# A change to a kernel

A Trainium2 kernel in Tile. Each change is traced through the code before it is run; then its result is given, and at the end why.

## The kernel

This version passes the check below. Parts that the changes do not touch are left out, as marked.

~~~python
from contextlib import ExitStack
import concourse.bass as bass
import concourse.tile as tile
from concourse import mybir
from concourse.bass import ds
from concourse._compat import with_exitstack
F32 = mybir.dt.float32
F16 = mybir.dt.float16
BF16 = mybir.dt.bfloat16
I32 = mybir.dt.int32
U32 = mybir.dt.uint32
U16 = mybir.dt.uint16
# ... lines 13 to 16 left out
PSUM = bass.MemoryType.PSUM
DRAM = bass.MemoryType.DRAM
N, D, P, NT = 625, 512, 125, 5
KC = D // 128
HALVES = ((0, 313), (313, 312))
EDGES = 10000
EC = EDGES // P
CAP = 32
EPS = 1e-5
NEG = -3.0e38
FAR = -1.0e30
HEADS = 8
STEPS = 25
BLOCKS = N // STEPS
# ... lines 31 to 37 stand in the diff
        self.tc, self.nc, self.ins, self.out = tc, tc.nc, ins, out
        nc = tc.nc
        pool = lambda name, bufs, **k: stack.enter_context(tc.tile_pool(name=name, bufs=bufs, **k))
        self.keep = pool("keep", 1)
        self.dram = pool("scratch", 1, space=DRAM)
        self.stack = stack
        self.open_mid("right")
        part = self.keep.tile([128, 1], F32, name="part")
        nc.gpsimd.iota(part, pattern=[[0, 1]], base=0, channel_multiplier=1,
                       allow_small_or_imprecise_dtypes=True)
        self.ident = self.keep.tile([128, 128], F32, name="ident")
        nc.vector.tensor_scalar(self.ident, self.iota[:, :128], part, None, op0=ALU.is_equal)
        self.ones = self.keep.tile([128, 128], F32, name="ones")
        nc.vector.memset(self.ones, 1.0)
        self.graph = {
            k: self.dram.tile([P, NT, N], F32, name=f"graph_{k}") for k in ("weighted", "mean", "sym")
        }
    def open_mid(self, side):
# ... lines 56 to 61 left out
        self.nc.gpsimd.iota(self.iota, pattern=[[1, N]], base=0, channel_multiplier=0,
                            allow_small_or_imprecise_dtypes=True)
        self.x = mid.tile([P, NT, D], F32, name="x")
    def weight(self, src, a, behind=None):
# ... lines 66 to 69 left out
        self.nc.sync.dma_start(v, src)
        return v
    def row_bcast(self, pool, src, n, name, bufs=None):
        t = pool.tile([128, n], F32, name=name, **({"bufs": bufs} if bufs else {}))
        self.nc.scalar.dma_start(t, bass.AP(tensor=src.tensor, offset=src.offset, ap=[[0, 128], [1, n]]))
        return t
    def columns(self, pool, ps, src, n, name):
        rows = self.small.tile([128, 128], F32, name="rows")
        self.nc.scalar.dma_start(rows[:n], src)
        return self.flip(pool, ps, rows, n, name)
    def flip(self, pool, ps, rows, n, name):
        pt = ps.tile([128, 512], F32, name="pt")
        self.nc.tensor.transpose(pt[:, :n], rows[:n], self.ident[:n, :n])
# ... lines 83 to 85 left out
    def rsqrt(self, out, v, shape):
# ... lines 87 to 92 left out
        nc.vector.tensor_scalar(s, s, -0.5, 1.5, op0=ALU.mult, op1=ALU.add)
# ... lines 94 to 111 left out
    def layernorm(self, dst, src, g=None, b=None, st=None):
        nc = self.nc
        mv = self.small.tile([P, NT, 2], F32, name="ln_mv")
        if st is None:
            st = self.small.tile([P, NT, 6], F32, name="ln_st")
            for t in range(NT):
                nc.vector.bn_stats(st[:, t], src[:, t])
# ... lines 119 to 124 left out
        for t in range(NT):
            if g is None:
                nc.vector.tensor_scalar(dst[:, t], src[:, t], mv[:, t, 0:1], r[:, t:t + 1],
                                        op0=ALU.subtract, op1=ALU.mult)
            else:
                nc.vector.scalar_tensor_tensor(dst[:, t], src[:, t], mv[:, t, 0:1], g[:P], op0=ALU.subtract, op1=ALU.mult)
                nc.vector.scalar_tensor_tensor(dst[:, t], dst[:, t], r[:, t:t + 1], b[:P], op0=ALU.mult, op1=ALU.add)
    def feature_major(self, ps, dst, src, copy=None):
        nc = self.nc
        for t in range(NT):
            pt = ps.tile([128, 512], F32, name="pt")
# ... lines 136 to 138 left out
            to, of = dst[:, :, t * P:(t + 1) * P], pt[:, :KC * P].rearrange("p (k n) -> p k n", k=KC)
            copy(to, of) if copy else self.copy(t, to, of)
    def copy(self, turn, dst, src):
        if turn % 2:
            self.nc.scalar.copy(dst, src)
        else:
            self.nc.vector.tensor_copy(dst, src)
    def top8(self, values, n, pool):
        nc = self.nc
        mx = pool.tile([P, n, 8], F32, name="top_v")
# ... lines 149 to 171 left out
    def aggregate_T(self, ps, dst, m, h):
        for f in range(KC):
            for i, (n0, w) in enumerate(HALVES):
                pa = ps.tile([128, 512], F32, name="pa")
# ... lines 176 to 189 left out
    def attention(self, qT, kT, v, wo, scale, topk, finish):
        nc, tc = self.nc, self.tc
        PAIRS = HEADS // 2
        turns = [(t, c) for t in range(NT) for c in range(PAIRS)]
        with ExitStack() as st:
            E = st.enter_context
            work = E(tc.tile_pool(name="att", bufs=2))
# ... lines 197 to 201 left out
            state = {}
# ... lines 203 to 247 left out
            def transposes(i, x):
                if not x:
                    state[i] = state[i], work.tile([P, 2, NT, P], F32, name="pT")
# ... lines 251 to 256 left out
                if x:
                    dst, src = pT[:, :, 4], rest_o[:P, :256].rearrange("p (x n) -> p x n", x=2)[:, :, :P]
# ... lines 259 to 262 left out
            def pv(i):
                t, c = turns[i]
                _, pT = state.pop(i)
                if c == 0:
                    state["oT"] = work.tile([128, PAIRS, P], F32, name="oT")
# ... lines 268 to 289 left out
            for i in range(n + 3):
                late = state.pop("late", None)
# ... lines 292 to 306 left out
def graph_and_L0_gnn(C):
    nc, tc, I = C.nc, C.tc, C.ins
    W0, W1 = 512, N - 512
    with ExitStack() as st:
        E = st.enter_context
        pool = E(tc.tile_pool(name="g", bufs=1))
        T = lambda shape, name, dtype=F32: pool.tile(shape, dtype, name=name)
# ... lines 314 to 343 left out
        late = T([P, EC], "late")
# ... lines 345 to 457 left out
        ps = E(tc.tile_pool(name="g_ps2", bufs=3, space=PSUM))
# ... lines 459 to 465 left out
        def targets(n0, w_):
            pr = ps.tile([128, 512], F32, name="pt")
# ... lines 468 to 482 left out
        def source_row(t):
# ... lines 484 to 487 left out
            pr = ps.tile([128, 512], F32, name="pt")
# ... lines 489 to 500 left out
            pt = ps.tile([128, 512], F32, name="pt")
# ... lines 502 to 505 left out
            ph = ps.tile([128, 512], F32, name="pt")
            C.linear(ph[:P], xT, t, w)
            nc.vector.tensor_add(h[:, t], ph[:P], bias[:P])
        C.stats = C.small.tile([P, NT, 6], F32, name="ln_st")
        def layer(t):
            po = ps.tile([128, 512], F32, name="pt")
# ... lines 512 to 538 left out
def L0_ffn(C):
    nc, tc, I = C.nc, C.tc, C.ins
    E8, FF = 8, 2048
    W = lambda name: I["L0_ffn_" + name]
    C.ahead = C.stack.enter_context(ExitStack())
    ahead = C.ahead.enter_context(tc.tile_pool(name="ahead", bufs=1))
    with ExitStack() as st:
# ... lines 546 to 550 left out
        loaded = {}
        def load(upto):
            for key in parts[len(loaded):upto]:
                e, q, n = key
                src = W(n)[e, :, q * 512:(q + 1) * 512] if n == "W1" else W(n)[e, q * 512:(q + 1) * 512, :]
# ... lines 556 to 563 left out
        C.layernorm(xn, C.x, st=C.stats)
# ... lines 565 to 612 left out
        sel = pool.tile([P, NT, E8], F32, name="sel")
        late = pool.tile([P, NT], F32, name="late")
        most = pool.tile([1, 1], I32, name="most")
        with ExitStack() as st2:
            E2 = st2.enter_context
            rpool = E2(tc.tile_pool(name="a_r", bufs=1))
            R = lambda shape, name: rpool.tile(shape, F32, name=name)
# ... lines 620 to 627 left out
            to = rpool.tile([P, NT], U32, name="to")
# ... lines 629 to 641 left out
            G = rpool.tile([P, NT, E8 * SLOTS], BF16, name="G")
# ... lines 643 to 646 left out
            oh, rank, base = (R([P, NT, E8], k) for k in ("oh", "rank", "base"))
            with tc.tile_pool(name="a_ps3", bufs=2, space=PSUM) as ps, tc.tile_pool(name="a_at", bufs=1) as work:
# ... lines 649 to 652 left out
                pg = ps.tile([P, NT, E8], F32, name="pg", bufs=1)
                for t in range(NT):
                    C.linear(pg[:, t], tT, t, gw)
                pr = pool.tile([P, NT, E8], F32, name="probs")
                nc.vector.tensor_tensor(pr, pg, gb[:P, None, :].to_broadcast([P, NT, E8]), ALU.add)
                mx = pool.tile([P, NT], F32, name="gmax")
# ... lines 659 to 704 left out
                    pt = ps.tile([128, 512], F32, name="pt")
# ... lines 706 to 709 left out
                    pt = ps.tile([128, 512], F32, name="pt")
# ... lines 711 to 716 left out
            work = E2(tc.tile_pool(name="a_work", bufs=2))
            ps_h = E2(tc.tile_pool(name="a_ps_h", bufs=2, space=PSUM))
            ps_y = E2(tc.tile_pool(name="a_ps_y", bufs=1, space=PSUM))
            ps_o = E2(tc.tile_pool(name="a_ps_o", bufs=1, space=PSUM))
            acc = [ps_o.tile([P, D], F32, name=f"eo{t}") for t in range(NT)]
            state = {}
            yt = work.tile([P, NT, D], F32, name="yt", bufs=1)
            gt = R([128, N], "gt")
# ... lines 725 to 738 left out
            def second(e, q):
                load(parts.index((e, q, "W2")) + 1 + RING)
                hid, w2 = state[e, q], loaded[e, q, "W2"]
                if q == 0:
                    state[e] = ps_y.tile([128, D], F32, name="y")
# ... lines 744 to 780 left out
def L0_late(C, pool, tT, sel):
    nc, tc = C.nc, C.tc
    E8 = 8
    W = lambda name: C.ins["L0_ffn_" + name]
# ... lines 785 to 793 left out
                pt = ps.tile([128, 512], F32, name="pt")
# ... lines 795 to 825 left out
    nc, tc, I = C.nc, C.tc, C.ins
# ... lines 827 to 829 left out
        ps = E(tc.tile_pool(name="b_ps", bufs=2, space=PSUM))
# ... lines 831 to 851 left out
def L1_ffn(C):
    nc, tc, I = C.nc, C.tc, C.ins
    G, EX, NG = 4, 8, 5
    ALL, AT = G * EX, 10
    W = lambda name: I["L1_ffn_" + name]
    with ExitStack() as st:
        E = st.enter_context
        pool = E(tc.tile_pool(name="c", bufs=1))
        R = lambda shape, name: pool.tile(shape, F32, name=name)
        ring = E(tc.tile_pool(name="c_w", bufs=RING))
        parts = [(g, q, n) for g in range(G) for q in range(2) for n in ("W1", "W2")]
        loaded = {}
        def load(upto):
            for key in parts[len(loaded):upto]:
                g, q, n = key
                w = ring.tile([128, 4, 512], F32, name="ring")
                src = W(n)[g, 4 * q:4 * q + 4]
# ... lines 869 to 881 left out
        C.gate_w = C.small.tile([128, KC, 4], F32, name="gate_w", bufs=1)
# ... lines 883 to 890 left out
        lg = pool.tile([P, NT, NG, EX], F32, name="lg")
# ... lines 892 to 904 left out
        before = R([P, P], "before")
# ... lines 906 to 915 left out
        to = pool.tile([P, 4, NT], U32, name="to")
# ... lines 917 to 923 left out
        with tc.tile_pool(name="c_ps", bufs=2, space=PSUM) as ps, tc.tile_pool(name="c_x", bufs=1) as xpool:
# ... lines 925 to 930 left out
            for t in range(NT):
                pg = ps.tile([P, G], F32, name="pg", bufs=1)
# ... lines 933 to 959 left out
            ohs, rank, base = (R1([P, NT, ALL], k) for k in ("ohs", "rank", "base"))
# ... lines 961 to 1010 left out
                pt = ps.tile([128, 512], F32, name="pt")
                nc.tensor.transpose(pt[:, :P], wide[:, t].rearrange("p g e -> p (g e)"), C.ident[:P, :P])
                C.copy(t, gT[:, t * P:(t + 1) * P], pt[:, :P])
            late, lj, slot = R([P, 4, NT], "late"), R([P, 2, NT], "lj"), R([P, 4, NT], "slot")
# ... lines 1015 to 1031 left out
        work = E(tc.tile_pool(name="c_work", bufs=3))
        ps_t = E(tc.tile_pool(name="c_ps_t", bufs=2, space=PSUM))
        ps_h = E(tc.tile_pool(name="c_ps_h", bufs=2, space=PSUM))
        ps_y = E(tc.tile_pool(name="c_ps_y", bufs=2, space=PSUM))
# ... lines 1036 to 1040 left out
            po = ps_g.tile([P, D], F32, name="pg")
# ... lines 1042 to 1049 left out
        state = {}
        def places(e):
            pt = ps_t.tile([128, KC, SLOTS], F32, name="pt")
            rows = fetched.pop(e).rearrange("s (p k) -> s k p", k=KC)
            for k in range(KC):
                nc.tensor.transpose(pt[:, k], rows[:, k], C.ident[:SLOTS, :SLOTS])
            state[e] = work.tile([128, KC, SLOTS], F32, name="xg", bufs=2)
# ... lines 1057 to 1059 left out
        def first(e):
# ... lines 1061 to 1066 left out
            state[e] = work.tile([128, SLOTS], F32, name="hid")
# ... lines 1068 to 1076 left out
        rows = {}
        def take(j):
            rows[j] = [work.tile([P, NT, D], F32, name=f"r{i}", bufs=1) for i in range(2)]
# ... lines 1080 to 1100 left out
                gain = ps_g.tile([P, D], F32, name="pg")
# ... lines 1102 to 1123 left out
def L1_late(C, zT, tf, ss, b1, made):
    nc, tc = C.nc, C.tc
    G, EX = 4, 8
    W = lambda name: C.ins["L1_ffn_" + name]
    with ExitStack() as st:
        E = st.enter_context
        pool = E(tc.tile_pool(name="cl", bufs=1))
# ... lines 1131 to 1139 left out
        for g in range(G):
            nc.vector.memset(out, 0.0)
            for ex in range(EX):
# ... lines 1143 to 1147 left out
                for n0, w in HALVES:
# ... lines 1149 to 1151 left out
                for t in range(NT):
                    po = ps_o.tile([P, D], F32, name="po")
                    nc.tensor.matmul(po, hid[:, t * P:(t + 1) * P], w2, start=True, stop=True)
                    nc.vector.scalar_tensor_tensor(out[:, t], po, gate[:, t, g, ex:ex + 1], out[:, t], op0=ALU.mult, op1=ALU.add)
            C.by_parts(made[g * N:(g + 1) * N].rearrange("(t p) d -> p t d", p=P), out)
def L2_gnn(C):
    nc, tc, I = C.nc, C.tc, C.ins
    EX = 4
    W = lambda name: I["L2_gnn_" + name]
    with ExitStack() as st:
# ... lines 1162 to 1168 left out
        with tc.tile_pool(name="d_ps", bufs=2, space=PSUM) as ps:
# ... lines 1170 to 1172 left out
            pg = ps.tile([P, NT, EX], F32, name="pg")
            for t in range(NT):
                C.linear(pg[:, t], xT, t, gw)
            pr = pool.tile([P, NT, 8], F32, name="probs")
            nc.vector.memset(pr, -1.0)
            p4 = pool.tile([P, NT, EX], F32, name="p4")
            nc.vector.tensor_tensor(p4, pg, gb[:P, None, :].to_broadcast([P, NT, EX]), ALU.add)
            mx = pool.tile([P, NT], F32, name="gmax")
            nc.vector.reduce_max(mx, p4, axis=AX.X)
            nc.vector.tensor_tensor(p4, p4, mx[:, :, None].to_broadcast([P, NT, EX]), ALU.subtract)
            nc.scalar.activation(p4, p4, AF.Exp)
            nc.vector.reduce_sum(mx, p4, axis=AX.X)
            nc.vector.reciprocal(mx, mx)
            nc.vector.tensor_tensor(pr[:, :, :EX], p4, mx[:, :, None].to_broadcast([P, NT, EX]), ALU.mult)
            tv, tf = C.top8(pr, NT, pool)
# ... lines 1188 to 1194 left out
        work = E(tc.tile_pool(name="d_work", bufs=2))
        ps_h = E(tc.tile_pool(name="d_ps_h", bufs=3, space=PSUM))
        ps_o = E(tc.tile_pool(name="d_ps_o", bufs=4, space=PSUM))
        for e in range(EX):
            wl, wr = (C.weight(W(n)[e, 0].rearrange("(k p) n -> p k n", p=128), KC) for n in ("Wl", "Wr"))
            hT = work.tile([128, KC, N], F32, name="hT")
            for c in range(KC):
                for n0, w in HALVES:
# ... lines 1203 to 1205 left out
                    nc.scalar.activation(hT[:, c, n0:n0 + w], ph[:, :w], AF.Relu,
# ... lines 1207 to 1210 left out
            for t in range(NT):
                po = ps_o.tile([P, D], F32, name="po")
                C.linear(po, hT, t, wl)
                C.copy(t, hw[:, t], po)
            for t in range(NT):
                po = ps_o.tile([P, D], F32, name="po")
                C.linear(po, hT, t, wr, stop=False)
# ... lines 1218 to 1223 left out
                else:
                    nc.vector.tensor_add(C.x[:, t], C.x[:, t], y)
                    C.seen(t)
def L2_ffn(C):
    nc, tc, I = C.nc, C.tc, C.ins
    S = 4
    W = lambda name: I["L2_ffn_" + name]
# ... lines 1231 to 1237 stand in the diff
        kept = [px.tile([P, D], F32, name=f"x{t}") for t in range(NT - 1)]
        st1 = E(ExitStack())
        pool = st1.enter_context(tc.tile_pool(name="e", bufs=1))
        wp = [pool.tile([128, KC, 3, 4, 3, 128], BF16, name=f"wp{e}") for e in range(S)]
        def load_whh(dst, e, g, s0, n):
            q = ORDER[g]
            nc.sync.dma_start(dst, W("WhhT")[:, e, s0:s0 + n, q * D:(q + 1) * D])
        def split(raw, e, g, s0, s):
            part = lambda i: wp[e][:, s0 + s, i, :, g].rearrange("p j (u r) -> p u j r", r=32)
            left = raw[:, s].rearrange("p (u j r) -> p u j r", u=4, j=4)
            if g == 2:
                nc.vector.tensor_scalar_mul(raw[:, s], raw[:, s], 2.0)
            nc.scalar.copy(part(0), left)
            nc.vector.tensor_tensor(left, left, part(0), ALU.subtract)
            nc.scalar.copy(part(1), left)
            nc.vector.tensor_tensor(part(2), left, part(1), ALU.subtract)
        halves = [(e, g, s0) for e in range(S) for g in range(3) for s0 in (0, 2)]
        with ExitStack() as st2:
            E2 = st2.enter_context
            p2 = E2(tc.tile_pool(name="e_in", bufs=1))
            xT = p2.tile([128, KC, N], F32, name="xT")
            x4d = C.dram.tile([P, D], F32, name="x4d")
            with tc.tile_pool(name="e_ps", bufs=2, space=PSUM) as ps:
                for t in range(NT - 1):
                    nc.scalar.copy(kept[t], C.x[:, t])
# ... lines 1263 to 1269 left out
            pgt = E2(tc.tile_pool(name="e_gt", bufs=2))
            st3 = E2(ExitStack())
            ps = st3.enter_context(tc.tile_pool(name="e_ps1", bufs=2, space=PSUM))
            wx = p2.tile([128, KC, 8], F32, name="wx")
            nc.scalar.dma_start(wx, W("WselT")[:, 8:12])
            wsel = pool.tile([128, 2, 4, 8], F32, name="wsel")
            nc.scalar.dma_start(wsel.rearrange("p a s e -> p (a s) e"), W("WselT")[:, 0:8])
            near = p2.tile([128, 2, 4, S], BF16, name="near")
            nc.vector.tensor_scalar_mul(near, wsel[:, :, :, :S], 0.5)
            nc.vector.tensor_scalar_mul(wsel[:, 1], wsel[:, 1], 0.5)
            b = praw.tile([64, 2, 128], F32, name="raw")
# ... lines 1281 to 1291 stand in the diff
            for n0, n in HALVES:
                pt = ps.tile([128, 512], F32, name="pt")
                for k in range(KC):
                    nc.tensor.matmul(pt[:S, :n], wx[:, k, :S], xT[:, k, n0:n0 + n], start=k == 0, stop=k == KC - 1)
                nc.vector.tensor_copy(rows[:, 1 + n0:1 + n0 + n], pt[:S, :n])
            nc.vector.scalar_tensor_tensor(less, rows[:, :N], -KEPT, rows[:, 1:], op0=ALU.mult, op1=ALU.add)
            spread = praw.tile([S, 128], F32, name="raw")
            nc.gpsimd.memset(spread, 0.0)
# ... lines 1300 to 1307 stand in the diff
                nc.vector.tensor_copy(drive[:, n0:n0 + n], pt[:, :n])
            pt = ps.tile([128, 512], F32, name="pt")
            nc.tensor.transpose(pt[:, :64], b[:, 0], C.ident[:64, :64])
            bias = p2.tile([128, 64], F32, name="bias")
# ... lines 1312 to 1323 stand in the diff
            def load(upto):
                while len(ahead) < upto:
                    turn = len(ahead)
                    if turn < 4 * S:
                        q = ORDER[TURNS[turn % 4]]
                        ahead.append(C.weight(W("WihT")[turn // 4, :, q * 512:(q + 1) * 512].rearrange("(k p) n -> p k n", p=128), KC))
                    else:
                        e = turn - 4 * S
                        wo[e] = C.weights.tile([128, 2048], F32, name="w").rearrange("p (k n) -> p k n", k=KC)
                        load_whh(wo[e], e, 3, 0, KC)
                        ahead.append(None)
            cell = p2.tile([128, N, 4], BF16, name="cell")
            def driven(g, gt, n0, n):
                c, x = cell[:, n0:n0 + n], gt[:, :n]
# ... lines 1338 to 1343 left out
                if g == 2:
                    nc.vector.scalar_tensor_tensor(c, c, 1.0, x, op0=ALU.add, op1=ALU.mult)
                else:
                    nc.vector.scalar_tensor_tensor(c, x, 1.0, c, op0=ALU.add, op1=ALU.mult)
            def share(e, i, n0, n):
                pg = ps.tile([128, 512], F32, name="pg")
                at = slice(32 * e, 32 * e + S)
                n = min(n, N - 1 - n0)
                for s in range(4):
                    nc.tensor.matmul(pg[at, :n], near[:, i, s], cell[:, n0:n0 + n, s], start=s == 0, stop=s == 3)
# ... lines 1354 to 1368 stand in the diff
                for r, g in enumerate(TURNS):
                    q = ORDER[g]
                    turn = e * 4 + r
                    w = ahead[turn]
                    pieces = []
                    for half in halves[turn * 2:turn * 2 + 2]:
# ... lines 1375 to 1378 left out
                    for n0, n in HALVES:
                        gt = pgt.tile([128, HALVES[0][1], 4], F32, name="gt")
                        for s in range(4):
                            pg = ps.tile([128, 512], F32, name="pg")
                            for k in range(KC):
                                nc.tensor.matmul(pg[:, :n], w[:, k, s * 128:(s + 1) * 128], xT[:, k, n0:n0 + n],
                                                 start=k == 0, stop=k == KC - 1)
                            c = (e * 4 + q) * 4 + s
                            if s % 2:
                                nc.scalar.activation(gt[:, :n, s], pg[:, :n], AF.Identity, scale=2.0 if g == 2 else 1.0,
                                                     bias=(bias_2 if g == 2 else bias)[:, c:c + 1])
                            elif g == 2:
                                nc.vector.tensor_scalar(gt[:, :n, s], pg[:, :n], bias[:, c:c + 1], 2.0, op0=ALU.add, op1=ALU.mult)
                            else:
                                nc.vector.tensor_scalar(gt[:, :n, s], pg[:, :n], bias[:, c:c + 1], None, op0=ALU.add)
                            if s % 2 and pieces:
                                split(*pieces.pop(0))
# ... lines 1396 to 1401 left out
                        then = [] if part is None else [(lambda a=(e, part, n0, n): share(*a), [(bases, [])] if n0 and turn == 4 * S - 2 else [])]
                        if g != 1:
                            waiting.append((lambda a=(g, gt, n0, n): driven(*a), then))
                        nc.sync.dma_start(gx[e, g, :, n0 * 4:(n0 + n) * 4], gt[:, :n].rearrange("p n c -> p (n c)"))
                    if len(halves) == 2 * turn + 2:
                        st4.close()
                        last = E(tc.tile_pool(name="e_wo", bufs=1, side="right"))
                        wo[3] = last.tile([128, KC, D], F32, name="wo3")
                        load_whh(wo[3], 3, 3, 0, KC)
            for f, _ in waiting:
                f()
            load(4 * S + 3)
            outer = C.outer
# ... lines 1415 to 1421 stand in the diff
        kept.append(C.x[:, NT - 1])
        with tc.tile_pool(name="e_ps4", bufs=3, space=PSUM) as ps:
            for t in range(NT):
                pt = ps.tile([P, D], F32, name="pt")
                for s in range(KC):
                    nc.tensor.transpose(pt[:, s * 128:(s + 1) * 128], hist[:, 1 + t * P:1 + (t + 1) * P, s], C.ident)
                if t < NT - 1:
                    nc.scalar.copy(C.x[:, t], kept[t])
                    kept[t] = C.x[:, t]
# ... lines 1431 to 1444 stand in the diff
    col = t_([128, 16, 3 * GAP + 1], "col")
    ga, go = t_([128, 12], "ga"), t_([128, 4], "go")
    act4, so = t_([128, 4, 4], "act4"), t_([128, 4], "so")
# ... lines 1448 to 1479 stand in the diff
        with nc.Block() as block:
            @block.sync
            def _(sync):
                for b in range(1, BLOCKS):
                    if b >= 2:
                        for f in free[b % 2]:
                            sync.wait_ge(f, b // 2)
                    for d in fetch(b):
                        d.then_inc(loaded[b % 2], 16)
# ... lines 1489 to 1500 stand in the diff
                body = lambda k: nc.body(name(k), valid_engines=[ET.PE])
                cell = pe.alloc_register("lstm_cell")
# ... lines 1503 to 1515 stand in the diff
                    for j in range(4):
                        m = pe.matmul(out[32 * j:32 * j + 2 * GAP + 1], upper[:, s],
                                      wp[e][:, s, i, j, gs[0]:gs[1]].rearrange("p g n -> p (g n)"), start=k == 0, stop=k == 11,
                                      skip_group_check=True)
                        yield m
                def opened(e, ss):
                    for s in ss:
                        for j in range(4):
                            m = pe.matmul(po[32 * j:32 * j + 1].rearrange("p (u r) -> p u r", r=32), left[:, s, 0:1],
                                          wo[e][:, s].rearrange("p (u j r) -> p j u r", u=4, j=4)[:, j],
                                          start=s == 0, stop=s == KC - 1, skip_group_check=True)
                    return m
                def tree(reg, k, to):
                    pe.br_lt(reg, 2, on_true=name(k + "01"), on_false=name(k + "23"))
                    with body(k + "01"):
                        pe.br_lt(reg, 1, on_true=name(to(0)), on_false=name(to(1)))
                    yield
                    with body(k + "23"):
                        pe.br_lt(reg, 3, on_true=name(to(2)), on_false=name(to(3)))
                    yield
                def guessed(e):
                    with body(f"guess{e}"):
                        logits()
                        pe.br(name(f"first{e}"))
# ... lines 1540 to 1565 stand in the diff
                    with body("missed"):
                        again = tree(cell, "again", lambda e: f"first{e}")
# ... lines 1568 to 1583 stand in the diff
                    act.wait_ge(sem["ga"], 2)
                    act.activation(act4[:, 0:3].rearrange("p g s -> p (g s)"), ga, AF.Tanh, scale=0.5).then_inc(sem["ifg"])
                    act.wait_ge(sem["ao"], 1)
                    act.activation(so, go, AF.Sigmoid).then_inc(sem["so"])
                    act.wait_ge(sem["c"], 1)
                    act.activation(th, c2, AF.Tanh, scale=0.5).then_inc(sem["th"])
# ... lines 1590 to 1624 stand in the diff
                        dve.reduce_sum(ga[:, :8], col[:, :8, ::GAP], axis=AX.X).then_inc(sem["ga"])
                        wait("b")
                        dve.transpose(col[:, 8:12, :32], pb.rearrange("p (b r) -> p b r", r=32)).then_inc(sem["tb"])
                        wait("tb")
# ... lines 1629 to 1634 stand in the diff
                        wait("to")
                        dve.tensor_tensor(go, col[:, 12:, 0], col[:, 12:, 3 * GAP], ALU.add).then_inc(sem["ao"])
                        wait("pr")
                        dve.scalar_tensor_tensor(c2, prod[:, 1], 0.5, prod[:, 0], op0=ALU.mult, op1=ALU.add
                                                 ).then_inc(sem["c"])
                        wait("so")
                        wait("th")
                        dve.tensor_tensor(hT, th, so, ALU.mult).then_inc(sem["h"])
                        wait("h")
# ... lines 1644 to 1650 stand in the diff
        nc.gpsimd.drain()
        for k in list(sem.values()) + loaded + free[0] + free[1]:
            nc.gpsimd.sem_clear(k)
def L3_gnn(C):
    nc, tc, I = C.nc, C.tc, C.ins
    W = lambda name: I["L3_gnn_" + name]
    K2 = 8
    with ExitStack() as st:
        E = st.enter_context
        pool = E(tc.tile_pool(name="f", bufs=1))
        ps = E(tc.tile_pool(name="f_ps", bufs=2, space=PSUM))
# ... lines 1662 to 1672 left out
        hT = pool.tile([128, K2, N], F32, name="hT")
        for j in range(2):
            for c in range(4):
                for n0, w in HALVES:
                    ph = ps.tile([128, 512], F32, name="pa")
                    C.linear_T(ph[:, :w], aT, n0, w, w1[j], c)
                    nc.scalar.activation(hT[:, j * 4 + c, n0:n0 + w], ph[:, :w], AF.Relu,
# ... lines 1680 to 1682 left out
        for t in range(NT):
            po = ps.tile([P, D], F32, name="po")
            C.linear(po, hT[:, 0:4], t, w2[0], stop=False)
            C.linear(po, hT[:, 4:8], t, w2[1], start=False)
            C.copy(t, hw[:, t], po)
        for t in range(NT):
# ... lines 1689 to 1692 left out
            nc.vector.scalar_tensor_tensor(C.x[:, t], y, 0.0, C.x[:, t], op0=ALU.max, op1=ALU.add)
            C.seen(t)
def L3_ffn(C):
    nc, tc, I = C.nc, C.tc, C.ins
    W = lambda name: I["L3_ffn_" + name]
    with ExitStack() as st:
# ... lines 1699 to 1703 left out
        with tc.tile_pool(name="h_ps", bufs=2, space=PSUM) as ps:
# ... lines 1705 to 1713 left out
            pb = C.columns(pool, ps, W("pos_b").rearrange("(k p) -> k p", p=128), KC, "pb")
            yT = pool.tile([128, KC, N], F32, name="yT")
            nc.vector.tensor_scalar_add(pw[:, :, 1], pw[:, :, 1], 1.0)
            for k in range(KC):
                y, x = yT[:, k], xT[:, k]
                nc.vector.tensor_scalar(y, x, pw[:, k, 1:2], pb[:, k:k + 1], op0=ALU.mult, op1=ALU.add)
                nc.vector.scalar_tensor_tensor(y[:, 1:], x[:, :N - 1], pw[:, k, 0:1], y[:, 1:],
                                               op0=ALU.mult, op1=ALU.add)
                nc.vector.scalar_tensor_tensor(y[:, :N - 1], x[:, 1:], pw[:, k, 2:3], y[:, :N - 1],
                                               op0=ALU.mult, op1=ALU.add)
            col = C.columns(pool, ps, W("qkv_b")[0:1024].rearrange("(c p) -> c p", p=128), 8, "col")
            for j, dst in enumerate((qT, kT)):
                w = C.weight(W("qkv_wT")[:, j * 512:(j + 1) * 512].rearrange("(k p) n -> p k n", p=128), KC)
                for c in range(KC):
                    for n0, n in HALVES:
# ... lines 1729 to 1739 left out
        rows = C.out.rearrange("(t p) d -> t p d", p=P)
# ... lines 1741 to 1749 left out
    C = Ctx(tc, ins, out, ctx)
    for phase in PHASES:
        phase(C)
def laid_out(inputs):
# ... lines 1754 to 1756 left out
    def gates(name):
        v = a.pop(name)
        v = v.reshape(4, 4, D, *v.shape[2:])
        return np.stack([v[:, 0], v[:, 1], v[:, 3], v[:, 2]], axis=1).reshape(4, 4 * D, *v.shape[3:])
# ... lines 1761 to 1785 left out
~~~

## The check

Each version is built for the chip and then run in the instruction-level simulator with its race detector on. The run must end, and the outputs must be finite and agree with the reference within bounds. A version can fail by a data race, a semaphore race, a deadlock, NaN or inf, wrong values, a read of memory that it has not written, or a refusal by the build. The simulator fills memory that was never written with NaN and refuses most reads of bytes that still belong to an earlier tile. Tile gives a tile its slot at its first write; tiles of one tag take their slots in the order in which the code first writes them, while other ready work may be reordered; a deadlock over slots is found when the kernel is built. The race detector takes semaphore waits and drains, with what follows from them, as order. Queue order serves between TensorE's matmuls and transposes, except in the row-tile case below; on another engine it does not order a compute instruction's write after an earlier compute instruction's read, whatever the distance. It also counts as data races, when nothing orders them, two engines on one PSUM bank and 32-partition quadrant, reads included; two matmuls from different row tiles of one tiling mode into one bank and quadrant; and two Pool instructions in which different Q7 cores both read or both write the same 16 partitions, the cores being counted from each operand's start partition. A wait on an engine's compute instruction covers its earlier compute instructions. Most reads of SBUF or PSUM bytes last written under another tensor's name are refused, padding included.

## Change 1, to the kernel above

~~~diff
--- before.py
+++ after.py
@@ -31,7 +31,6 @@
 SLOTS = 128
 RING = 6
 GAP = 11
-ROW = 20
 KEPT = 0.45
 class Ctx:
     def __init__(self, tc, ins, out, stack):
@@ -1231,7 +1230,8 @@
     ORDER = (0, 1, 3, 2)
     TURNS = (0, 2, 3, 1)
     gx = C.dram.tile([S, 4, 128, N * 4], F32, name="gx")
-    xs = C.dram.tile([1, (N + 1) * ROW], F32, name="xs")
+    xl = C.dram.tile([S, N + 1], F32, name="xl")
+    xv = C.dram.tile([S, S, N + 1], F32, name="xv")
     with ExitStack() as st:
         E = st.enter_context
         px = E(tc.tile_pool(name="e_px", bufs=1, space=PSUM))
@@ -1281,11 +1281,10 @@
             for i, name in enumerate(("b_ih", "b_hh")):
                 nc.scalar.dma_start(b[:, i], W(name))
             nc.vector.tensor_add(b[:, 0], b[:, 0], b[:, 1])
-            sel = p2.tile([P, NT, ROW], F32, name="sel")
-            bsel = p2.tile([128, 2, S], F32, name="bsel")
-            src = W("b_sel")
-            nc.scalar.dma_start(bsel[:, 0], bass.AP(tensor=src.tensor, offset=src.offset, ap=[[0, 128], [1, S]]))
-            nc.vector.tensor_scalar_mul(bsel[:, 1], bsel[:, 0], 1.0 - KEPT)
+            bsel = p2.tile([128, 1], F32, name="bsel")
+            nc.vector.memset(bsel, 0.0)
+            for e in range(S):
+                nc.scalar.dma_start(bsel[32 * e:32 * e + S], W("b_sel").rearrange("(i o) -> i o", o=1))
             rl = pgt.tile([128, HALVES[0][1], 4], F32, name="gt").rearrange("p n c -> p (n c)")
             rows, less = rl[:S, :N + 1], rl[:S, N + 1:2 * N + 1]
             nc.vector.memset(rows[:, 0:1], 0.0)
@@ -1300,8 +1299,6 @@
             for e in range(S):
                 nc.vector.tensor_copy(spread[:, 32 * e:32 * e + S], C.ident[:S, :S])
             drive = p2.tile([128, N], BF16, name="drive")
-            ident = p2.tile([128, 128], BF16, name="ident_b")
-            nc.vector.tensor_copy(ident, C.ident)
             for n0, n in HALVES:
                 pt = ps.tile([128, 512], F32, name="pt")
                 nc.tensor.matmul(pt[:, :n], spread, less[:, n0:n0 + n], start=True, stop=True)
@@ -1312,12 +1309,13 @@
             nc.vector.tensor_copy(bias, pt[:, :64])
             bias_2 = p2.tile([128, 64], F32, name="bias_2")
             nc.vector.tensor_scalar_mul(bias_2, bias, 2.0)
-            pt = ps.tile([P, NT, S], F32, name="ps")
-            for t in range(NT):
-                nc.tensor.transpose(pt[:, t], rows[:S, 1 + t * P:1 + (t + 1) * P], C.ident[:S, :S])
-            nc.vector.tensor_tensor(sel[:, :, :S], pt, bsel[:P, 0, None].to_broadcast([P, NT, S]), ALU.add)
-            nc.vector.memset(sel[0:1, 0, 0:1], 0.0)
-            nc.vector.memset(sel[0:1, 0, 1:S], FAR)
+            lx = pgt.tile([128, HALVES[0][1], 4], F32, name="gt").rearrange("p n c -> p (n c)")[:S, :N + 1]
+            nc.vector.tensor_scalar(lx[:, :N], rows[:, 1:], bsel[:S], None, op0=ALU.add)
+            nc.vector.memset(lx[:, 0:1], FAR)
+            nc.vector.memset(lx[0:1, 0:1], 0.0)
+            nc.vector.memset(lx[:, N:], 0.0)
+            nc.scalar.dma_start(xl, lx)
+            nc.vector.tensor_scalar_mul(bsel, bsel, 1.0 - KEPT)
             st3.close()
             ps = E2(tc.tile_pool(name="e_ps2", bufs=4, space=PSUM))
             ahead, wo = [], [None] * S
@@ -1354,15 +1352,11 @@
                 to = drive[at, n0 + 1:n0 + 1 + n]
                 nc.vector.tensor_tensor(to, pg[at, :n], to, ALU.add)
             def bases():
-                base = sel[:, :, S:].rearrange("p t (e i) -> p t e i", e=S)
-                for a, b in ((0, 4), (4, NT)):
-                    pt = ps.tile([128, 512], F32, name="pg").bitcast(BF16)
-                    for t in range(a, b):
-                        nc.tensor.transpose(pt[:P, (t - a) * 128:(t - a + 1) * 128], drive[:, t * P:(t + 1) * P], ident)
-                    nc.vector.tensor_tensor(base[:, a:b], pt[:P, :(b - a) * 128].rearrange("p (t e r) -> p t e r", e=S, r=32)[:, :, :, :S],
-                                            bsel[:P, 1, None, None].to_broadcast([P, b - a, S, S]), ALU.add)
-                nc.scalar.dma_start(xs[0, :N * ROW].rearrange("(t p e) -> p t e", p=P, e=ROW), sel)
-                nc.scalar.dma_start(xs[:, N * ROW:], sel[0:1, 0])
+                base = pgt.tile([128, HALVES[0][1], 4], F32, name="gt").rearrange("p n c -> p (n c)")[:, :N + 1]
+                nc.vector.tensor_scalar(base[:, :N], drive, bsel, None, op0=ALU.add)
+                nc.vector.memset(base[:, N:], 0.0)
+                for e in range(S):
+                    nc.scalar.dma_start(xv[e], base[32 * e:32 * e + S])
             waiting = []
             load(1)
             for e in range(S):
@@ -1415,7 +1409,7 @@
         hist = E(tc.tile_pool(name="e_hist2", bufs=1, side="right")).tile([128, N + 1, KC], F32, name="hist")
         state = st1.enter_context(tc.tile_pool(name="e_state", bufs=1))
         with tc.tile_pool(name="e_ps3", bufs=1, space=PSUM) as ps:
-            recurrence(C, state, ps, wp, wo, wsel, gx, xs, hist)
+            recurrence(C, state, ps, wp, wo, wsel, gx, xl, xv, hist)
         st1.close()
         C.open_mid("left")
         nc.sync.dma_start(C.x[:, NT - 1], x4d)
@@ -1431,14 +1425,15 @@
                 nc.vector.tensor_add(C.x[:, t], kept[t], pt)
                 C.seen(t)
     outer.close()
-def recurrence(C, pool, ps, wp, wo, wsel, gx, xs, hist):
+def recurrence(C, pool, ps, wp, wo, wsel, gx, xl, xv, hist):
     nc, tc = C.nc, C.tc
     S = 4
     t_ = lambda shape, name, dtype=F32: pool.tile(shape, dtype, name=name)
     gxb = [t_([128, S * 4, STEPS, 4], f"gxb{i}") for i in range(2)]
-    xsb = [t_([1, (STEPS + 1) * ROW], f"xsb{i}") for i in range(2)]
+    xlb = [t_([1, S, STEPS + 1], f"xlb{i}") for i in range(2)]
+    xvb = [t_([S, S, STEPS + 1], f"xvb{i}") for i in range(2)]
     xrow = t_([1, 8], "xrow")
-    gl, gm, gi = t_([1, 8], "gl"), t_([1, 8], "gm"), t_([1, 8], "gi", U32)
+    gl, gm, gi = t_([S, 8], "gl"), t_([S, 8], "gm"), t_([S, 8], "gi", U32)
     left = t_([128, KC, 2 * GAP + 1], "left")
     hT, r1, r2 = (left[:, :, k * GAP] for k in range(3))
     upper = left.bitcast(BF16)[:, :, 1::2]
@@ -1448,32 +1443,34 @@
     c2 = act4[:, 3]
     prod = t_([128, 2, 4], "prod")
     th = t_([128, 4], "th")
-    mx, ix = t_([1, 8], "mx"), t_([1, 8], "ix", U32)
+    mx, ix = t_([S, 8], "mx"), t_([S, 8], "ix", U32)
     pa = ps.tile([128, 256], F32, name="pa")
     pb = ps.tile([128, 128], F32, name="pb")
     po = ps.tile([128, 128], F32, name="po")
     spare = ps.tile([128, 512], F32, name="spare")
-    lg = spare[0:1, 0:8]
+    lg = spare[0:S, 0:8]
     nc.vector.memset(left, 0.0)
     nc.vector.memset(act4, 0.0)
     for t in (pa, pb, po):
         nc.vector.memset(t, 0.0)
     nc.vector.memset(xrow, FAR)
     nc.vector.memset(gl, FAR)
-    one = C.ones[0:1, 0:1]
-    names = "gl gm g x lg mx ix dx pc gs a ta b tb ga ifg o to ao pr c so th h r hb".split()
-    sem = {k: nc.alloc_semaphore(f"lstm_{k}") for k in names}
+    ones = C.ones[0:1, 0:S]
+    late = "g x a ta b tb ga ifg o to ao pr c so th".split()
+    early = "lg mx ix gl gm gs h r hb".split()
+    sem = {k: nc.alloc_semaphore(f"lstm_{k}") for k in late + early}
     nums = [getattr(v, "num", v) for v in sem.values()]
     assert nums == list(range(nums[0], nums[0] + len(nums))), nums
-    every = range(nums[0], nums[0] + len(nums))
-    for k in ("cl", "go", "ga0"):
+    late, early = range(nums[0], nums[len(late)]), range(nums[len(late)], nums[-1] + 1)
+    for k in ("cl", "go", "ga0", "ce"):
         sem[k] = nc.alloc_semaphore(f"lstm_{k}")
     loaded = [nc.alloc_semaphore(f"lstm_dma{i}") for i in range(2)]
     free = [[nc.alloc_semaphore(f"lstm_free_{k}{i}") for k in ("dve", "act")] for i in range(2)]
     def fetch(b):
         return (nc.sync.dma_start(gxb[b % 2].rearrange("p a u c -> p a (u c)"),
                                   gx[:, :, :, b * STEPS * 4:(b + 1) * STEPS * 4].rearrange("s q p f -> p (s q) f")),
-                nc.sync.dma_start(xsb[b % 2], xs[0:1, b * STEPS * ROW:((b + 1) * STEPS + 1) * ROW]))
+                nc.sync.dma_start(xvb[b % 2], xv[:, :, b * STEPS:(b + 1) * STEPS + 1]),
+                nc.sync.dma_start(xlb[b % 2], xl[:, b * STEPS:(b + 1) * STEPS + 1].rearrange("(o i) n -> o i n", o=1)))
     fetch(0)
     nc.scalar.activation(th[0:1, 0:1], C.ones[0:1, 0:1], AF.Tanh)
     with tc.tile_critical():
@@ -1489,12 +1486,13 @@
             @block.gpsimd
             def _(pool):
                 with pool.Fori(0, N):
-                    pool.wait_ge(sem["dx"], 1)
-                    pool.wait_ge(sem["pc"], 1)
-                    pool.sem_clear(every)
-                    pool.sem_inc(sem["cl"])
-                    pool.sem_inc(sem["go"])
-                    pool.sem_inc(sem["ga0"])
+                    pool.wait_ge(sem["lg"], 1)
+                    pool.sem_clear(late)
+                    for k in ("go", "ga0", "cl"):
+                        pool.sem_inc(sem[k])
+                    pool.wait_ge(sem["ga"], 1)
+                    pool.sem_clear(early)
+                    pool.sem_inc(sem["ce"])
             @block.tensor
             def _(pe):
                 name = lambda k: f"lstm_pe_{k}"
@@ -1503,13 +1501,13 @@
                 guess = pe.alloc_register("lstm_guess")
                 def logits():
                     pe.wait_ge(sem["x"], 1)
-                    pe.matmul(lg, one, xrow, start=True, stop=False)
+                    pe.matmul(lg, ones, xrow, start=True, stop=False)
                     pe.wait_ge(sem["c"], 1)
                     for s in range(KC):
-                        pe.matmul(lg, c2[:, s:s + 1], wsel[:, 1, s], start=False, stop=False)
+                        pe.matmul(lg, c2[:, s:s + 1].to_broadcast([128, S]), wsel[:, 1, s], start=False, stop=False)
                     pe.wait_ge(sem["h"], 1)
                     for s in range(KC):
-                        m = pe.matmul(lg, hT[:, s:s + 1], wsel[:, 0, s], start=False, stop=s == KC - 1)
+                        m = pe.matmul(lg, hT[:, s:s + 1].to_broadcast([128, S]), wsel[:, 0, s], start=False, stop=s == KC - 1)
                     m.then_inc(sem["lg"])
                 def gates(e, out, gs, k):
                     s, i = divmod(k, 3)
@@ -1540,26 +1538,25 @@
                     with body(f"first{e}"):
                         opened(e, (0,))
                         pe.wait_ge(sem["hb"], 1)
-                        for k in range(12):
+                        for k in range(11):
                             list(gates(e, pa, (0, 2), k))
                         pe.wait_ge(sem["ix"], 1)
                         pe.reg_load(cell, ix[0:1, 0:1])
                         pe.br_eq(cell, e, on_true=name(f"rest{e}"), on_false=name("missed"))
                     with body(f"rest{e}"):
-                        pe.sem_inc(sem["pc"])
-                        list(gates(e, pb, (2, 3), 0))
                         pe.wait_ge(sem["cl"], 1).then_inc(sem["cl"], -1)
-                        for k in range(1, 12):
+                        list(gates(e, pa, (0, 2), 11))[-1].then_inc(sem["a"])
+                        for k in range(12):
                             ms = list(gates(e, pb, (2, 3), k))
-                            if k == 1:
-                                ms[0].then_inc(sem["a"])
                         ms[-1].then_inc(sem["b"])
                         opened(e, range(1, KC)).then_inc(sem["o"])
+                        pe.matmul(spare[:, 128:384], C.ident, wo[0][:, 0, :256], start=True, stop=True)
+                        pe.wait_ge(sem["g"], 1)
+                        pe.reg_load(guess, gi[e:e + 1, 0:1])
                         pe.br(name("next"))
+                pe.wait_ge(sem["g"], 1)
+                pe.reg_load(guess, gi[0:1, 0:1])
                 with pe.Fori(0, N):
-                    pe.wait_ge(sem["g"], 1)
-                    pe.matmul(spare[:, 128:384], C.ident, wo[0][:, 0, :256], start=True, stop=True)
-                    pe.reg_load(guess, gi[0:1, 0:1])
                     for half in enumerate(tree(guess, "guess", lambda e: f"guess{e}")):
                         for e in (2 * half[0], 2 * half[0] + 1):
                             guessed(e)
@@ -1568,16 +1565,14 @@
                         next(again)
                     next(again)
                     nc.switch_bb(name("next"))
-                pe.wait_ge(sem["g"], 1)
-                logits()
             @block.scalar
             def _(act):
                 for n in range(N):
                     b, u = divmod(n, STEPS)
                     if b and not u:
-                        act.wait_ge(loaded[b % 2], 32 * ((b + 1) // 2))
+                        act.wait_ge(loaded[b % 2], 48 * ((b + 1) // 2))
                     act.wait_ge(sem["ga0"], 1).then_inc(sem["ga0"], -1)
-                    act.copy(xrow[:, :S], xsb[b % 2][:, (u + 1) * ROW:(u + 1) * ROW + S]).then_inc(sem["x"])
+                    act.copy(xrow[:, :S], xlb[b % 2][:, :, u + 1]).then_inc(sem["x"])
                     m = act.copy(hist[:, n], hT)
                     if u == STEPS - 1 and b < BLOCKS - 2:
                         m.then_inc(free[b % 2][1])
@@ -1590,35 +1585,33 @@
             @block.vector
             def _(dve):
                 wait = lambda k, n=1: dve.wait_ge(sem[k], n)
-                def index():
-                    wait("lg")
-                    dve.max(mx, lg).then_inc(sem["mx"])
-                    wait("mx")
-                    dve.max_index(ix, mx, lg).then_inc(sem["ix"])
                 dve.memset(gi.bitcast(F32), 0.0).then_inc(sem["g"])
-                dve.tensor_copy(xrow[:, :S], xsb[0][:, :S]).then_inc(sem["x"])
+                dve.tensor_copy(xrow[:, :S], xlb[0][:, :, 0]).then_inc(sem["x"])
                 dve.memset(c2, 0.0).then_inc(sem["c"])
                 dve.memset(hT, 0.0).then_inc(sem["h"])
                 dve.memset(th, 0.0).then_inc(sem["hb"])
-                index()
                 for b in range(BLOCKS):
                     if b:
-                        dve.wait_ge(loaded[b % 2], 32 * ((b + 1) // 2))
+                        dve.wait_ge(loaded[b % 2], 48 * ((b + 1) // 2))
                     gxs = gxb[b % 2].rearrange("p (e g) u c -> p e g u c", e=S)
                     with dve.Fori(0, STEPS) as u:
-                        wait("ix").then_inc(sem["dx"])
+                        wait("lg")
+                        dve.max(mx, lg).then_inc(sem["mx"])
+                        dve.scalar_tensor_tensor(gl[:, :S], lg[:, :S], KEPT, xvb[b % 2][:, :, ds(u + 1, 1)].rearrange("p i u -> p (i u)"),
+                                                 op0=ALU.mult, op1=ALU.add).then_inc(sem["gl"])
+                        wait("mx")
+                        dve.max_index(ix, mx, lg).then_inc(sem["ix"])
+                        wait("gl")
+                        dve.max(gm, gl).then_inc(sem["gm"])
+                        wait("go").then_inc(sem["go"], -1)
+                        wait("gm")
+                        dve.max_index(gi, gm, gl).then_inc(sem["g"])
+                        wait("ix")
                         cell = nc.values_load(ix[0:1, 0:1], engines=(ET.DVE,), min_val=0, max_val=S - 1,
                                               skip_runtime_bounds_check_because="the argmax of four")
-                        wait("go").then_inc(sem["go"], -1)
                         dve.tensor_copy(col[:, :, 3 * GAP], gxs[:, ds(cell, 1), :, ds(u, 1), :].rearrange("p a g u c -> p (a g) (u c)")
                                         ).then_inc(sem["gs"])
                         wait("gs")
-                        dve.scalar_tensor_tensor(gl[:, :S], lg[:, :S], KEPT, xsb[b % 2][:, ds(u * ROW + (cell * S + ROW + S), S)], op0=ALU.mult, op1=ALU.add
-                                                 ).then_inc(sem["gl"])
-                        wait("gl")
-                        dve.max(gm, gl).then_inc(sem["gm"])
-                        wait("gm")
-                        dve.max_index(gi, gm, gl).then_inc(sem["g"])
                         wait("a")
                         dve.transpose(col[:, :8, :32], pa.rearrange("p (b r) -> p b r", r=32)).then_inc(sem["ta"])
                         wait("ta")
@@ -1629,6 +1622,7 @@
                         dve.reduce_sum(ga[:, 8:], col[:, 8:12, ::GAP], axis=AX.X).then_inc(sem["ga"])
                         wait("o")
                         dve.transpose(col[:, 12:, :32], po.rearrange("p (s r) -> p s r", r=32)).then_inc(sem["to"])
+                        wait("ce").then_inc(sem["ce"], -1)
                         wait("ifg")
                         dve.scalar_tensor_tensor(prod, act4[:, 0:2], 1.0, act4[:, 2:4], op0=ALU.add, op1=ALU.mult
                                                  ).then_inc(sem["pr"])
@@ -1644,7 +1638,6 @@
                         dve.tensor_tensor(r1, hT, upper[:, :, 0], ALU.subtract).then_inc(sem["r"])
                         wait("r")
                         dve.tensor_tensor(r2, r1, upper[:, :, GAP], ALU.subtract).then_inc(sem["hb"])
-                        index()
                     if b < BLOCKS - 2:
                         dve.drain().then_inc(free[b % 2][0])
                 dve.tensor_copy(hist[:, N], hT)
~~~

### Trace

1. Hunks in order.
 - `ROW` goes; DRAM `xs` becomes `xl` [4, 626] and `xv` [4, 4, 626].
 - `bsel` becomes [128, 1], filled by a memset and four DMAs; `sel` goes.
 - bf16 `ident` goes; `lx` is a "gt" tile of `pgt`, stored to `xl`.
 - `bases()` writes `base`, another "gt" tile, to `xv`.
 - `recurrence` takes `xl, xv`; `xsb` becomes `xlb` and `xvb`; `gl gm gi mx ix` and `lg` have 4 partitions.
 - Semaphores split into `late` (15) and `early` (9), plus `ce`; `dx` and `pc` go. `fetch` returns three DMAs.
 - Pool clears twice per step; PE moves the dummy matmul and the guess load; ACT and DVE wait for 48s; DVE takes the argmax at the head of a step.

2. Preparation values. `bsel` is zeroed, then `bsel[32 * e:32 * e + S]` receives b_sel, so partition 32e+i holds b[i]. `lx[:, :N]` is `rows[:, 1:]` plus `bsel[:S]`, i.e. logit i on partition i. Column 0 becomes FAR, then 0 on partition 0, which matches the old `sel` edits. `bsel` is then scaled by 1-KEPT, and `base[:, :N]` is `drive` plus it. Old `base` held drive[32e+i] plus (1-KEPT)·b[i]; the new one is the same without transposing. Column 625 is set to zero in both `lx` and `base`. Every byte stored was written. The length of `b_sel` is set in lines left out; four is what the old AP read.

3. The "gt" slots: could `base` starve? The tag has 2 bufs of 1252 fp32 per partition; `lx` and `base` use 626. `rl` takes slot 0, `lx` slot 1; neither needs a later tile to be released. `bases` hangs behind `share`, which hangs behind `driven` for turn 14, n0 = 313. By then all gate tiles that `driven` reads have been read in code order. Only turn 15's tiles remain, g = 1, read by their store alone. No cycle appears.

4. Fetch counts. `fetch` gives three DMAs, 16 each: 48. Block 1: `loaded[1]` ≥ 48·1. Block 2: `loaded[0]` ≥ 48·(3//2) = 48, block 0 being outside the count. Block 24: 48·12, after blocks 2, 4, ..., 24, twelve fetches. Each sum is the full count, so no partial arrivals matter. The last source columns are 600..625 of 626. `u + 1` reaches 25 of 26. Refills wait on `free`, which a DVE drain and ACT's `hist` copy at u = 24 raise, after their last reads of `xvb` and `xlb`.

5. Operands. `xvb` is [e, i, u]; `ds(u + 1, 1)` then "p i u -> p (i u)" asks for [4, 4] with step 26. It merges a size-1 inner dim; the builder's handling is not printed, but the pattern is expressible. `lg` [4, 8] comes from M = 4 stationaries with step 0 (`to_broadcast([128, S])`), so all four rows equal the old row. `C.ones[0:1, 0:S]` is [1, 4], xrow [1, 8]. `gl` columns 4..7 are FAR on four partitions. Only one tensor input of the `scalar_tensor_tensor` is in PSUM, as the Trainium skill's PSUM page requires. `gi[e:e + 1, 0:1]` is a register load, not a lane operand.

6. Late clear, first trip. DVE raises g, x, c, h, hb. PE waits g, loads gi (0), then waits x, c, h and raises lg. Pool sees lg, clears 15 semaphores, raises go, ga0, cl. Could a wait on a late semaphore still be pending? PE's g, x, c precede lg. On a middle trip, ACT's ga, ao, c precede th; DVE waits th before the instruction that raises h; PE waits h before lg. DVE's own late waits precede h. All closed by that chain.

7. Increments after the late clear. PE's a, b, o follow `wait_ge(sem["cl"], 1)`. ACT's x and ifg follow ga0. DVE's g follows go, and its later ones too. PE's g wait in `rest` comes after cl, so a g of the previous step cannot satisfy it. The next x and c waits come after that g.

8. Early clear at `pool.wait_ge(sem["ga"], 1)`. The first ga needs `a`, which PE raises after waiting h, hb and ix. On DVE the waits lg, mx, gl, gm, ix, gs stand before `wait("a")`; h and r belong to the step before. The second ga increment only follows the first on DVE, and ACT needs 2, so the wait for 1 is not ambiguous. New h, r, hb stand after `wait("ce")`. Does PE's next h wait risk a stale h? PE first waits c, which DVE raises after ce; the old h was cleared before. The missed path repeats hb and ix while both remain up, since `a` is not yet raised.

9. Deadlock? Order per step: lg, then DVE's mx, gl, ix without Pool, and Pool's go in parallel; g after go; PE's ix then cl; a; ga; ce; c; h. PE waits g only after raising a, b and o. No edge returns. Logits run 625 times, DVE waits lg 625 times, Pool loops 625 times. go, ga0, cl and ce are each raised once and taken once. The final x and hb are not waited on inside the block; the clears after it follow `block` and a drain, where the unchanged code also left its last `ix` unwaited. Whether leaving the block orders them is not printed: the point stays open but is not altered in kind.

10. PSUM bank `spare`. The moved dummy writes all four quadrants of the bank that DVE reads through `lg`. Readers: `max`, `scalar_tensor_tensor`, `max_index(ix, ...)`, the last raising ix. PE waits ix in `first` before `rest`, and that wait covers the earlier two readers. The next `lg` read follows the next lg increment. The dummy's start clears the bank's written bits, but it precedes the logits group, which opens with its own start. Closed.

11. Other PSUM. `pa` now finishes at k = 11 in `rest`; its last matmul raises a, then PE goes on in `pb`, another bank. A miss after k = 10 reopens with start at k = 0, `skip_group_check=True`. `po` slot 0 is opened after h, which follows DVE's `to` transpose.

12. SBUF write-after-read. xrow: ACT after ga0, after lg. gi: DVE after go, after PE's load. gl and gm: the g wait on PE leads to lg. mx: ix is waited on. hT: DVE waits b and o before; ACT's hist copy precedes th. c2: PE's read precedes lg. ix: PE's load precedes a.

13. Weighing. No race, stale wait or cycle was found; the arithmetic equals the old. The riskiest new access is the dummy write to `spare` beside DVE's reads of `lg`, closed by `pe.wait_ge(sem["ix"], 1)`. Small remaining doubts are builder acceptance of the size-1 merge and the zero-step stationary. The forecast is a pass.

Verdict before the run: it passes the check (chance of passing: 84 in 100).

### Result

The version passed the check. It also gave the right result on a Trainium2 chip.

## Why change 1 passed

A near version failed with a semaphore race:

~~~text
SemaphoreRace: PE (I-18082) waits for semaphore $121 lstm_h >= 1 but is not ordered after Pool (I-18059) (cleared it to 0), which can make it false again: on hardware the wait may pass before that, after it, or never.
~~~

From that version to this one:

~~~diff
--- before.py
+++ after.py
@@ -1623,4 +1623,5 @@
                         wait("o")
                         dve.transpose(col[:, 12:, :32], po.rearrange("p (s r) -> p s r", r=32)).then_inc(sem["to"])
+                        wait("ce").then_inc(sem["ce"], -1)
                         wait("ifg")
                         dve.scalar_tensor_tensor(prod, act4[:, 0:2], 1.0, act4[:, 2:4], op0=ALU.add, op1=ALU.mult
@@ -1631,5 +1632,4 @@
                         dve.scalar_tensor_tensor(c2, prod[:, 1], 0.5, prod[:, 0], op0=ALU.mult, op1=ALU.add
                                                  ).then_inc(sem["c"])
-                        wait("ce").then_inc(sem["ce"], -1)
                         wait("so")
                         wait("th")
~~~

The weakest place is `pe.wait_ge(sem["h"], 1)` in `logits()`. `h` is in `early`, which Pool clears only after `pool.wait_ge(sem["ga"], 1)`, so until then the previous step's `h` still reads 1.

PE waits for `c` before `h`. In this version DVE takes `wait("ce")` before `prod`, and the `c2` instruction that raises `c` comes later. Hence Pool's clear of `early` precedes `ce`, `ce` precedes `c`, and `c` precedes PE's wait. Only the new `h` can satisfy it, since DVE raises that after `ce` too.

In the near version the wait for `ce` stood just after the `c2` instruction. It still came before the new `h`, but `c` no longer implied the clear. PE could pass `c` and meet the old `h` before, or lose it during, the clear. The message says this: PE's wait on `lstm_h` "is not ordered after Pool (I-18059) (cleared it to 0)". The likely chip effect in the near version, logits from an unfinished `hT`, is not run.

The deciding rule comes from the message: a wait must be ordered after a clear that can make it false again, unless the clear is ordered after the wait. The chain itself is in the printed code.

The trace in hindsight. Step 8 decided it: "PE first waits c, which DVE raises after ce; the old h was cleared before" is exactly the order that the near version lacked. Step 13 ranks the dummy write to `spare` as riskiest; its closing line holds, but the near run broke at `h`. The counts recompute: 25 blocks of 25 steps, 48 per fetch, 48·12 for block 24, twelve counted fetches, turn 14 for `bases`. Step 3's order of `driven` and `bases` rests partly on left-out lines, and step 2's length of `b_sel` on another. The pass settles, for the build and the check, step 5's size-1 merge and zero-step stationary, step 3's slots and step 9's clears after the block.

To carry over. When one bulk semaphore clear is split into groups cleared at different times, check for each wait that an earlier wait on the same engine already implies that group's clear; that the clear precedes the new increment is not enough.
